# A change to a kernel

A Trainium2 kernel in raw Bass. Each change is traced through the code before it is run; then its result is given, and at the end why.

## The inputs

From the reference program:

~~~python
kernel_name = 'mk_xattn_ffn_d2_seqx_r4_4ac187'
~~~

The reference program's inputs, by name, type and shape:

~~~text
x: float32 [4, 1024, 256]
ctx_1024: float32 [4, 64, 256]
L0_xattn_conv_w: float32 [4, 256, 256]
L0_xattn_conv_b: float32 [256]
L0_ffn_routing_W: float32 [8, 256]
L0_ffn_expert_bias: float32 [8]
L0_ffn_sW1: float32 [256, 128]
L0_ffn_sb1: float32 [128]
L0_ffn_sW2: float32 [128, 256]
L0_ffn_sb2: float32 [256]
L0_ffn_rW1: float32 [8, 256, 128]
L0_ffn_rb1: float32 [8, 128]
L0_ffn_rW2: float32 [8, 128, 256]
L0_ffn_rb2: float32 [8, 256]
L1_xattn_Wq: float32 [256, 1024]
L1_xattn_bq: float32 [1024]
L1_xattn_Wk: float32 [256, 1024]
L1_xattn_bk: float32 [1024]
L1_xattn_Wv: float32 [256, 1024]
L1_xattn_bv: float32 [1024]
L1_xattn_Wo: float32 [1024, 256]
L1_xattn_bo: float32 [256]
L1_ffn_Wr: float32 [256, 8]
L1_ffn_W1: float32 [8, 256, 384]
L1_ffn_W2: float32 [8, 384, 256]
L1_ffn_W3: float32 [8, 256, 384]
~~~

## The kernel

This version passes the check below. Parts that the changes do not touch are left out, as marked.

~~~python
from contextlib import ExitStack
import numpy as np
import concourse.bass as bass
from concourse import mybir
F32 = mybir.dt.float32
F32R = mybir.dt.float32r
BF16 = mybir.dt.bfloat16
I32 = mybir.dt.int32
ALU = mybir.AluOpType
ACT = mybir.ActivationFunctionType
AX = mybir.AxisListType
P = 128
NB, T, D = 4, 1024, 256
DC = D // P
S = 64
TILES = NB * T // P
BT = T // P
BATCHES = ((0, 1, 2), (3,))
GROUPS = len(BATCHES)
G0 = [g[0] * BT for g in BATCHES]
GT = [len(g) * BT for g in BATCHES]
GM = max(GT)
E = 8
E9 = E + 1
H0, H1 = 128, 384
QT = 4
QN = QT * P
QUADS = TILES // QT
LG = 2
LT = TILES // LG
LQ = QUADS // LG
LS = 2 * LT + E
# ... lines 33 to 42 stand in the diff
CONV = 512
RATE = 4
# ... lines 45 to 51 stand in the diff
MAGIC = 1597463007.0
def build(nc, x, ctx_in, conv_w, conv_b, rout_w, rout_b, sw1, sb1, sw2, sb2, rw1, rb1, rw2, rb2,
          wq, bq, wk, bk, wv, bv, wo, bo, wr, w1, w2, w3, out):
    st = ExitStack()
    with st:
        st.enter_context(nc.allow_non_contiguous_dma(reason="bias columns and router weights, small"))
        def sb(name, shape, dt=F32, stack=st):
            return stack.enter_context(nc.sbuf_tensor(name, shape, dt))
        def sem(name):
            return st.enter_context(nc.semaphore(name))
        X = sb("X", [P, TILES, D])
        crow = sb("crow", [65, 2 * D + P])
        zero4 = sb("zero4", [P, XW])
        def carve(mem, at, n, pattern=None, **k):
            v = mem[:, at:at + n]
            return v.rearrange(pattern, **k) if pattern else v
# ... lines 68 to 72 left out
        cols = sb("cols", [P, COLS])
# ... lines 74 to 82 left out
        ta, tb, tc_ = (sb(n, [P, TILES * E]) for n in ("ta", "tb", "tc"))
        L = sb("L", [P, TILES, E])
        oh12 = sb("oh12", [P, 2, TILES, E])
        oh1, oh2 = oh12[:, 0, :, :], oh12[:, 1, :, :]
        wk12 = sb("wk12", [P, 2 * TILES * E])
# ... lines 88 to 90 left out
        hot2 = sb("hot2", [P, 2, TILES])
# ... lines 92 to 95 left out
        segm = sb("segm", [P, GROUPS, E * GM])
        segl = segm[:, 1, E * GT[1]:E * GT[1] + E * LT]
        thr = sb("thr", [P, GM])
        slotno = sb("slotno", [P, SM])
        te, ti, ones8 = (sb(n, [P, E]) for n in ("te", "ti", "ones8"))
        wt = [sb(f"wt{k}", [P, TILES]) for k in range(2)]
# ... lines 102 to 108 stand in the diff
        colb = sb("colb", [P, PAIRS])
# ... lines 110 to 115 stand in the diff
        s1 = ExitStack()
        N0 = sb("N0", [P, TILES, XW], stack=s1)
        wq_sb, wk_sb, wv_sb = (sb(n, [P, DC, NHEAD * DH], stack=s1)[:, :, :] for n in ("wq_sb", "wk_sb", "wv_sb"))
        wo_sb = sb("wo_sb", [P, PAIRS, D], stack=s1)[:, :, :]
        wqT = sb("wqT", [P, PAIRS, D], stack=s1)[:, :, :]
        kvbd = sb("kvbd", [P, 4, NB * P], stack=s1)
# ... lines 122 to 150 left out
        N = [None, sb("N1", [P, GT[1], XW])]
        B = sb("B", [P, 4096])
        s3 = ExitStack()
# ... lines 154 to 157 left out
        vraw = B[:, 0:2048].rearrange("p (m n) -> p m n", m=4)
        def pieces(v, k):
            v = v[k][:, :, :]
            return v.rearrange("p c (m n) -> p (c m) n", n=512) if v.shape[1] == DC else v.rearrange("p (m c) n -> p m (c n)", c=2)
        pr = [sb(f"pr{k}", [P, HK], stack=s3)[:, :] for k in range(2)]
        prh, prl = (sb(n, [P, HK], F32R, s3) for n in ("prh", "prl"))
# ... lines 164 to 189 stand in the diff
            u_norm q_cs
            pre_t pre_ts wqt_p wqt_sb k_p k_sb v_p v_sb a_p vw_p st_sb st_out00 st_out01 st_out02 st_out10 st_out11 st_out12 st_out20 st_out21 st_out22 st_out30 st_out31 st_out32
            b2_in b2_hi b2_lo b2_zero sw_in rw_in
            l_sa l_sb l_sc2 l_nr l_tp l_xa l_xd l_lg l_lt l_tn l_ev l_su l_hs l_sy l_xu
            f_tp f_xt f_h f_hs f_y f_ys
            l_ga l_gb
            n_r t_p xt_a xt_d ro_p ro_sb ro_t
# ... lines 197 to 203 stand in the diff
                self.eng, self.own, self.n = eng, own, 0
            def meet(self):
                self.n += 1
                self.eng.drain()
                self.eng.sem_inc(s[self.own], 1)
# ... lines 209 to 213 left out
        def _(sp):
# ... lines 215 to 219 left out
            def memory_rows(b):
# ... lines 221 to 223 left out
                sp.dma_start(N0[:, t0 + 4:t0 + 7, 0:D],
                             x[b, CONV + S:T - S, :].rearrange("(t p) d -> p t d", p=P)).then_inc(s[f"s_in{b}"], 16)
# ... lines 226 to 269 left out
            def routed_rows(g):
# ... lines 271 to 278 left out
                first, last = LS * g, LS * g + LS
                def load(j):
                    if j >= XB:
                        sp.wait_ge(s["f_ys"], j - XB + 1)
                    sp.dma_start(fx[j % XB], XS[j * P:j * P + P, :]).then_inc(s[f"xs_in{j % XB}"], 16)
                for j in range(first, first + AHEAD):
                    load(j)
                for j in range(first, last):
                    if j + AHEAD < last:
                        load(j + AHEAD)
                    sp.wait_ge(s["f_ys"], j + 1)
                    sp.dma_start(YL[g][(j - first) * P:(j - first + 1) * P, :], fy[j % YB]).then_inc(s[f"ys_out{j % YB}"], 16)
# ... lines 291 to 338 stand in the diff
                        sp.wait_ge(s["av_ld"], 8)
                    else:
# ... lines 341 to 346 stand in the diff
                        if i == 2:
                            sp.wait_ge(s["a_xu"], TILES)
                        c, e = i // 2, E // 2 * (i % 2)
                        for half, w in enumerate((w1, w3)):
                            sp.dma_start(w13l[:, c, e:e + E // 2, half * H1:half * H1 + H1].bitcast(F32),
                                         w[e:e + E // 2, c * P:c * P + P, :].rearrange("e p h -> p e h")).then_inc(s[f"w_in{i}"], 16)
                    sp.wait_ge(s["sc2"], 16 * GT[0])
                    for c in range(HC1):
# ... lines 355 to 362 stand in the diff
            po.memset(ones[:, :], 1.0)
            po.memset(sh1[:, :], 0.0)
            po.drain()
            po.affine_select(out=ident[:, :], in_=ident[:, :], compare_op=ALU.not_equal, fill=1.0,
                             base=0, pattern=[[-1, P]], channel_multiplier=1)
            po.drain()
            po.sem_inc(s["consts"], 1)
# ... lines 370 to 379 left out
            po.affine_select(out=sel, in_=sel, compare_op=ALU.not_equal, fill=1.0,
                             base=P - S // RATE, pattern=[[-(S // RATE), NB], [-1, P]], channel_multiplier=1)
# ... lines 382 to 384 left out
            po.sem_inc(s["consts"], 1)
# ... lines 386 to 389 left out
            po.sem_inc(s["b2_zero"], 1)
# ... lines 391 to 397 left out
            po.memset(N0[:, :, D:XW], 0.0)
            po.memset(upper[:, :], 0.0)
            po.memset(ones_b[:, :], 1.0)
            po.memset(ones8[:, :], 1.0)
            po.memset(segm[:, :, :], 1.0)
# ... lines 403 to 408 stand in the diff
            po.drain()
            for g in range(GROUPS):
                po.memset(segm[:, g, 0:E * GT[g]].rearrange("p (e t) -> p e t", e=E)[:, :, 0:1], 0.0)
            po.memset(segl.rearrange("p (e t) -> p e t", e=E)[:, :, 0:1], 0.0)
            po.affine_select(out=upper[:, :], in_=upper[:, :], compare_op=ALU.is_ge, fill=1.0,
                             base=0, pattern=[[-1, P]], channel_multiplier=1)
            po.drain()
            po.sem_inc(s["consts"], 1)
# ... lines 417 to 424 left out
            def send_rows(g):
                po.wait_ge(s[f"zeroed{g}"], 16 * (1, PAIRS)[g])
                po.wait_ge(s["rout"], g + 1)
                half = LT // 2
# ... lines 429 to 431 left out
                for t, done in parts:
                    po.wait_ge(s[done], 16 * half * (g + 1))
# ... lines 434 to 436 left out
            def collect(b, k, t0, t1):
                if k:
                    po.wait_ge(s["l_ga"], 16 * BT * (b + 1))
                    if b:
                        po.wait_ge(s["l_gb"], 16 * BT * b)
                for t in range(t0, t1):
                    po.indirect_dma_start(
                        X[:, t, :], None, YL[b // 2], bass.IndirectOffsetOnAxis(ap=slot_y[k][:, t:t + 1], axis=0),
                        compute_op=ALU.add).then_inc(s["l_gb" if k else "l_ga"], 16)
            def routed_done(g):
                po.wait_ge(s["l_xu"], LQ * (g + 1))
                for b in range(YB):
                    po.wait_ge(s[f"ys_out{b}"], 16 * LS * (g + 1) // YB)
            for g in range(LG):
                send_rows(g)
            routed_done(0)
            for b in range(2):
# ... lines 454 to 461 stand in the diff
                raw, high, low = ((araw, Ah, Al), (vraw, Vh, Vl))[v]
                po.tensor_tensor(pieces(low, k)[:, m, :], raw[:, m, :], pieces(high, k)[:, m, :].bitcast(F32),
                                 ALU.subtract).then_inc(s["av_l"], 1)
            def scale(n):
                v = pr[n % 2].rearrange("p (h n) -> p h n", n=S)
                po.wait_ge(s["a_sm"], n + 1)
                po.tensor_tensor(v, v, sm[n % 2][:, :].rearrange("p (a b) -> p a b", b=1).to_broadcast([P, NHEAD, S]),
                                 ALU.mult).then_inc(s["a_pn"], 1)
            def scatter(g, k, t0, t1):
                for t in range(G0[g] + t0, G0[g] + t1):
                    po.indirect_dma_start(
                        XS, bass.IndirectOffsetOnAxis(ap=slot[k][:, t:t + 1], axis=0),
                        N[g][:, t - G0[g], :], None).then_inc(s[f"sc{k + 1}"], 16)
            def second(g):
# ... lines 476 to 498 stand in the diff
                for r in range(BT):
                    scale(b * BT + r)
# ... lines 501 to 504 left out
                    for _ in range(1 if 2 <= r < 6 else 3):
                        if late:
# ... lines 507 to 512 stand in the diff
            for r in range(BT):
                scale(G0[1] + r)
                if r < half:
                    scatter(0, 0, ahead + step * r, ahead + step * r + step)
# ... lines 517 to 521 left out
            for i in range(3):
                po.wait_ge(s["w_hi"], i + 1)
                low, high = (v[:, i // 2, E // 2 * (i % 2):E // 2 * (i % 2) + E // 2, :] for v in (w13l, w13h))
                po.tensor_tensor(low, low.bitcast(F32), high.bitcast(F32), ALU.subtract).then_inc(s["w_lop"], 1)
            po.wait_ge(s["sc2"], 16 * GT[0])
            po.wait_ge(s["rout"], LG + 2)
# ... lines 528 to 536 stand in the diff
            def mm(o, l, r, start, stop):
                return nc.tensor.matmul(o, l, r, start=start, stop=stop)
            pe.wait_ge(s["consts"], 1)
# ... lines 540 to 553 left out
            pe.wait_ge(s["consts"], 2)
# ... lines 555 to 683 left out
            def routed(g):
                first, last_ = LS * g, LS * g + LS
                def xpose(j):
                    pe.wait_ge(s[f"xs_in{j % XB}"], 16 * (j // XB + 1))
                    if j >= 2:
                        pe.wait_ge(s["f_xt"], j - 1)
                    for c in range(DC):
                        last = nc.tensor.transpose(bank[j % 2][:, c * P:c * P + P], fx[j % XB][:, c * P:c * P + P], ident[:, :])
                    last.then_inc(s["f_tp"], 1)
                def up(j):
                    pe.wait_ge(s["f_xt"], j + 1)
                    if j >= 2:
                        pe.wait_ge(s["f_hs"], j - 1)
                    for c in range(DC):
                        last = mm(bank[2 + j % 2][:, 0:P], fw1[j % 2][:, c * P:c * P + P], fxT[j % 2][:, c, :], c == 0, c == DC - 1)
                    last.then_inc(s["f_h"], 1)
                def down(j):
                    ex = pe.value_load(eid[0:1, j:j + 1], min_val=0, max_val=E - 1)
                    pe.wait_ge(s["f_hs"], j + 1)
                    if j >= 2:
                        pe.wait_ge(s["f_ys"], j - 1)
                    o = bank[(7, 5)[j % 2]][:, 0:D]
                    mm(o, fh[j % 2], rw2_sb[:, bass.ds(ex, 1), :].rearrange("p a n -> p (a n)"), True, False)
                    mm(o, ones_r, b2p[:, bass.ds(ex, 1), :].rearrange("p a n -> p (a n)"), False, True).then_inc(s["f_y"], 1)
# ... lines 708 to 738 left out
            def router(g):
                k0, quads, cols = G0[g] // QT, GT[g] // QT, E * GT[g]
# ... lines 741 to 775 left out
            def experts():
                def xpose(j, b, b4, early=False):
                    pe.wait_ge(s[f"xs_in{b4}"], (j - b4) * 4 + (16 + XS0))
                    if not early:
                        pe.wait_ge(s["e_xl"], j)
                    for c in range(DC):
                        last = nc.tensor.transpose(bank[0][:, c * P:c * P + P], xs[b4][:, c * P:c * P + P], ident[:, :])
                    last.then_inc(s["e_tp"], 1)
                def up(j, b, early=False):
# ... lines 785 to 795 left out
                def hpose(j, b, early=False):
                    pe.wait_ge(s["e_hg"], j + 1)
                    if not early:
                        pe.wait_ge(s["e_ht"], j - 1)
                    for c in range(HC1):
                        last = nc.tensor.transpose(bank[6 + b][:, c * P:c * P + P], hs[b][:, c * P:c * P + P], ident[:, :])
                    last.then_inc(s["e_htp"], 1)
                def down(j, b, early=False):
                    ex = pe.value_load(eid[0:1, bass.ds(j, 1)], min_val=0, max_val=E - 1)
                    pe.wait_ge(s["e_ht"], j + 1)
                    if not early:
                        pe.wait_ge(s["e_ys"], j)
                    for c in range(HC1):
                        last = mm(bank[1][:, 0:D], hT[b][:, c, :], w2_sb[:, c, bass.ds(ex, 1), :].rearrange("p a n -> p (a n)"),
                                  c == 0, c == HC1 - 1)
                    last.then_inc(s["e_y"], 1)
# ... lines 812 to 816 left out
                up(1, 1, True)
                hpose(0, 0, True)
                xpose(2, 0, 2)
                up(2, 0)
                hpose(1, 1, True)
# ... lines 822 to 842 stand in the diff
                    if not first:
                        pe.wait_ge(s["a_xl"], n)
                    for c in range(DC):
                        last = nc.tensor.transpose(bank[6][:, c * P:c * P + P], xn_a[b][:, c * P:c * P + P], ident[:, :])
                    last.then_inc(s["a_tp"], 1)
                def logits(n, b, k, early):
# ... lines 849 to 851 left out
                    for h in range(2):
                        cols = slice(512 * h, 512 * h + 512)
# ... lines 854 to 889 left out
                for b_ in BATCHES[g]:
                    k, first = b_ % 2, b_ * BT
# ... lines 892 to 934 left out
        def _(ac):
# ... lines 936 to 1017 left out
            def shared(g):
                def silu(q):
                    ac.wait_ge(s["l_su"], q + 1)
                    if q >= 2:
                        ac.wait_ge(s["l_sy"], q - 1)
                    act(hsh[q % 2], bank[2 + q % 2], ACT.Silu, bias=b1c[:, E:E9]).then_inc(s["l_hs"], 1)
# ... lines 1024 to 1038 left out
            def routed(g):
                first, last_ = LS * g, LS * g + LS
                def silu(j):
                    ac.wait_ge(s["f_h"], j + 1)
                    if j >= 2:
                        ac.wait_ge(s["f_y"], j - 1)
                    act(fh[j % 2], bank[2 + j % 2][:, 0:P], ACT.Silu, bias=fw1[j % 2][:, W1 - 1:W1]).then_inc(s["f_hs"], 1)
                def scale(j):
                    ac.wait_ge(s["f_y"], j + 1)
                    if j >= YB:
                        ac.wait_ge(s[f"ys_out{j % YB}"], 16 * (j // YB))
                    act(fy[j % YB], bank[(7, 5)[j % 2]][:, 0:D], ACT.Copy, scale=fx[j % XB][:, D:D + 1]).then_inc(s["f_ys"], 1)
# ... lines 1051 to 1123 left out
            def experts():
                def xcopy(j, b, b4, early=False, fresh=False):
                    ac.wait_ge(s["e_tp"], j + 1)
                    if not early:
                        ac.wait_ge(s["e_g"], j - 1)
                    if not fresh:
                        ac.wait_ge(s["e_ys"], j - 3)
                    act(wcol[:, b4:b4 + 1], xs[b4][:, D:D + 1], ACT.Copy)
                    act(xTh[b][:, :, :], bank[0][:, 0:D].rearrange("p (c n) -> p c n", c=DC), ACT.Copy).then_inc(s["e_xt"], 1)
                def silu(j, b, early=False):
                    ac.wait_ge(s["e_h"], j + 1)
                    if not early:
                        ac.wait_ge(s["e_htp"], j - 1)
                    act(hs[b], bank[2 + b][:, 0:H1], ACT.Silu).then_inc(s["e_hs"], 1)
# ... lines 1138 to 1145 stand in the diff
                silu(1, 1, True)
                xcopy(2, 0, 2, False, True)
                silu(2, 0)
                xcopy(3, 1, 3, False, True)
                scale(0, 0, 0, True)
# ... lines 1151 to 1170 stand in the diff
                    if not early:
                        ac.wait_ge(s["a_lg"], n - 1)
                    act(xah[b][:, :, :], bank[6][:, 0:D].rearrange("p (c n) -> p c n", c=DC), ACT.Copy).then_inc(s["a_xh"], 1)
# ... lines 1174 to 1176 left out
                def phigh(n, first):
# ... lines 1178 to 1180 left out
                    for h in range(2):
                        act(prh[:, 512 * h:512 * h + 512], bank[4 + h], ACT.Copy).then_inc(s["a_ph"], 1)
                def split_high(k, m, v):
                    raw, high = ((araw, Ah), (vraw, Vh))[v]
                    act(pieces(high, k)[:, bass.ds(m, 1), :], raw[:, bass.ds(m, 1), :], ACT.Copy).then_inc(s["av_h"], 1)
# ... lines 1186 to 1194 left out
                def step(n, r, at, first, split=None):
                    if at >= 2:
                        phigh(n + (r - 2), first)
                    if split:
                        split_high(*split, 0)
                    if at < GT[g] - 1 and not (g and at == 0):
                        xhigh(n + (r + 1), 1 - r, first and at == 0)
                    if split:
                        split_high(*split, 1)
                    expo(n + r, r)
# ... lines 1205 to 1231 left out
        def _(ve):
            meet = Marks(ve, "bar_dve").meet
            tt, ts, stt = nc.vector.tensor_tensor, nc.vector.tensor_scalar, nc.vector.scalar_tensor_tensor
            def bc(v, n):
                return v.rearrange("p (a b) -> p a b", b=1).to_broadcast([P, v.shape[1], n])
            def rep(v, n):
                return v.rearrange("p (b a) -> p b a", b=1).to_broadcast([P, n, v.shape[1]])
# ... lines 1239 to 1366 left out
            def places(n, cols, prefix, totals, tot_, inc_, cm, heads, base, nslots, at, t0, done):
                e3 = "p (e t) -> p e t"
                ta_, tb_ = ta[:, 0:cols], tb[:, 0:cols]
# ... lines 1370 to 1373 left out
                last_t = inc_.rearrange(e3, e=E)[:, :, n - 1:n]
# ... lines 1375 to 1385 left out
                tb3 = tb_.rearrange(e3, e=E)
# ... lines 1387 to 1390 left out
                wk = wk12[:, 0:2 * cols].rearrange("p (k t e) -> p k t e", k=2, e=E)
# ... lines 1392 to 1428 left out
                ve.sem_inc(s["rout"], 1)
# ... lines 1430 to 1433 left out
            def routed(g):
# ... lines 1435 to 1438 left out
                for j in range(LS * g, LS * g + LS):
# ... lines 1440 to 1451 left out
                    if g and i >= 0 and i % 4 == 0 and i < 32:
# ... lines 1453 to 1455 left out
                        tt(pieces(low, 0)[:, m, :], raw[:, m, :], pieces(high, 0)[:, m, :].bitcast(F32), ALU.subtract).then_inc(s["av_ld"], 1)
            def routed_norm(b):
                ve.wait_ge(s["l_gb"], 16 * BT * (b + 1))
# ... lines 1459 to 1469 left out
            shared_add(LQ)
            shared_add(LQ + 1)
# ... lines 1472 to 1477 stand in the diff
                ln_finish(xstats, t0, TILES, shifted=g == 0)
                if g == 0:
                    ve.wait_ge(s["consts"], 4)
                def rows_in(k):
                    for t in range(QT * k, QT * k + QT):
# ... lines 1483 to 1492 left out
                ve.wait_ge(s["ro_t"], k0 + quads)
# ... lines 1494 to 1502 left out
                tt(M3, oh1[:, 0:n, :], oh2[:, 0:n, :], ALU.add).then_inc(s["r_m"], 1)
                w0, w1_ = wt[0][:, t0:t0 + n], wt[1][:, t0:t0 + n]
                tt(w1_, m2[:, 0:n], m1[:, 0:n], ALU.subtract).then_inc(s["spa"], 1)
                ve.wait_ge(s["spd"], LG + g + 1)
                ts(w0, w1_, 1.0, None, ALU.add)
                ve.drain()
                nc.vector.reciprocal(w0, w0)
                ve.drain()
# ... lines 1511 to 1519 stand in the diff
                    tt(low, low.bitcast(F32), high.bitcast(F32), ALU.subtract).then_inc(s["w_lod"], 1)
            def experts():
                def gate(j, b):
                    ve.wait_ge(s["e_hs"], j + 1)
                    ve.wait_ge(s["e_g"], j + 1)
                    tt(hs[b], bank[4 + b][:, 0:H1], hs[b], ALU.mult).then_inc(s["e_hg"], 1)
                def hcopy(j, b, early=False):
                    ve.wait_ge(s["e_htp"], j + 1)
# ... lines 1528 to 1563 stand in the diff
                def rows_in(n, b, early):
                    if not early:
                        ve.wait_ge(s["a_tp"], n - 1)
                    ts(xn_a[b], row(X, n), meanp[:, bass.ds(n, 1)], rstd[:, bass.ds(n, 1)], ALU.subtract, ALU.mult).then_inc(s["a_xn"], 1)
                def xlow(n, b, early):
                    ve.wait_ge(s["a_xh"], n + 1)
                    if not early:
                        ve.wait_ge(s["a_lg"], n - 1)
                    tt(xal[b][:, :, :], bank[6][:, 0:D].rearrange("p (c n) -> p c n", c=DC), xah[b][:, :, :].bitcast(F32),
                       ALU.subtract).then_inc(s["a_xl"], 1)
                def shift(n, b, early):
# ... lines 1575 to 1580 left out
                    tt(pr[b].rearrange("p (h n) -> p h n", n=S), lg, bc(mx[:, :], S), ALU.subtract).then_inc(s["a_sub"], 1)
# ... lines 1582 to 1586 left out
                def plow(n, first):
                    for h in range(2):
# ... lines 1589 to 1591 left out
                        cols = slice(512 * h, 512 * h + 512)
                        last = tt(prl[:, cols], bank[4 + h], prh[:, cols].bitcast(F32), ALU.subtract)
                    last.then_inc(s["a_pl"], 1)
                def add(n):
# ... lines 1596 to 1673 left out
~~~

## The check

Each version is built for the chip and then run in the instruction-level simulator with its race detector on. The run must end, and the outputs must be finite and agree with the reference within bounds. A version can fail by a data race, a semaphore race, a deadlock, NaN or inf, wrong values, a read of memory that it has not written, or a refusal by the build. The simulator fills memory that was never written with NaN and refuses most reads of bytes that still belong to an earlier tile. The race detector takes semaphore waits and drains, with what follows from them, as order. Queue order serves between TensorE's matmuls and transposes, except in the row-tile case below; on another engine it does not order a compute instruction's write after an earlier compute instruction's read, whatever the distance. It also counts as data races, when nothing orders them, two engines on one PSUM bank and 32-partition quadrant, reads included; two matmuls from different row tiles of one tiling mode into one bank and quadrant; and two Pool instructions in which different Q7 cores both read or both write the same 16 partitions, the cores being counted from each operand's start partition. A wait on an engine's compute instruction covers its earlier compute instructions. Most reads of SBUF or PSUM bytes last written under another tensor's name are refused, padding included.

## Change 1, to the kernel above

~~~diff
--- before.py
+++ after.py
@@ -33,10 +33,13 @@
 LA = LG * LS
 HC1 = H1 // P
 XW = 260
-SLOTS = [2 * n + E for n in GT]
-SLOT0 = [sum(SLOTS[:g]) for g in range(GROUPS)]
-SM = max(SLOTS)
-SA = sum(SLOTS)
+SA = 2 * TILES + E - 1
+FULL = 2 * GT[0] - E + 1
+OPEN = 2 * GT[0] + E
+EARLY = FULL // 4 * 4
+SM = SA
+ROWS = NB * T
+MERGE = 59
 NHEAD, DH = 16, 64
 PAIRS = NHEAD // 2
 HK = NHEAD * S
@@ -45,7 +48,7 @@
 DEEP = 3
 XB, YB = 8, 4
 AHEAD = 6
-XS0, YS0 = 16 * LA // XB, 16 * LA // YB
+XS0 = 16 * LA // XB
 EPS = 1e-5
 COLS = 3 * PAIRS + E9 + DC * E
 W1 = DC * H0 + 1
@@ -102,7 +105,9 @@
         slots, slots_y = (sb(n, [P, 2, TILES], I32) for n in ("slots", "slots_y"))
         slot, slot_y = ([v[:, k, :] for k in range(2)] for v in (slots, slots_y))
         eid_f = sb("eid_f", [P, SM])
-        eid = sb("eid", [P, SA], I32)
+        eid = sb("eid", [P, LA], I32)
+        e_f, left, first_open = (sb(n, [P, E]) for n in ("e_f", "left", "first_open"))
+        opened = sb("opened", [P, 2])
         mx = sb("mx", [P, NHEAD])
         sm = [sb(f"sm{k}", [P, NHEAD]) for k in range(2)]
         xstats = sb("xstats", [P, TILES, 6])
@@ -110,6 +115,9 @@
         meanp = sb("meanp", [P, TILES])
         warm = sb("warm", [P, 8])
         minus = sb("minus", [P, 1])
+        sy = ExitStack()
+        ym = sb("ym", [P, 2, 2, QT, D], stack=sy)
+        sy.close()
         araw = sb("araw", [P, 4, HK // 2])
         small_raw = araw[0:COLS, 0, 0:P]
         Cx = araw[:, 2:4, :].rearrange("p a (b n) -> p (a b) n", n=D)
@@ -164,26 +172,28 @@
         xn_a = [sb(f"xna{k}", [P, D], stack=s3)[:, :] for k in range(2)]
         xah, xal = ([sb(f"{n}{k}", [P, DC, P], F32R, s3) for k in range(2)] for n in ("xah", "xal"))
         N[0] = sb("N0g", [P, GT[0], XW], stack=s3)
+        fill = sb("fill", [P, YB, XW], stack=s3)
         s3.close()
         w13l = sb("w13l", [P, DC, E, 2 * H1], F32R)
         w2_sb = sb("w2_sb", [P, HC1, E, D])
         w13h = sb("w13h", [P, DC, E, 2 * H1], F32R)
         xs = [carve(B, XW * k, XW) for k in range(4)]
         xTh, xTl = ([sb(f"{n}{k}", [P, DC, P], F32R) for k in range(2)] for n in ("xTh", "xTl"))
-        hs = [carve(B, 1552 + H1 * k, H1) for k in range(2)]
-        hT = [carve(B, 2320 + H1 * k, H1, "p (c n) -> p c n", c=HC1) for k in range(2)]
-        ys = [carve(B, 3088 + 256 * k, 256) for k in range(2)]
+        hs = [carve(B, 1040 + H1 * k, H1) for k in range(2)]
+        hT = [carve(B, 1808 + H1 * k, H1, "p (c n) -> p c n", c=HC1) for k in range(2)]
+        ys = [carve(B, 2576 + 256 * k, 256) for k in range(YB)]
         wcol = carve(B, 3600, 4)
+        yid = L[:, :, :].rearrange("p t e -> p (t e)").bitcast(I32)[:, 0:SA]
         xnT4 = [carve(B, 1024 * k, 1024, "p (c n) -> p c n", c=DC) for k in range(2)]
         tot = carve(B, 0, E * GM)
         inc = carve(B, 256, E * GM)
-        cmp = carve(B, 2048, SM * E)
+        cmp = carve(B, 2048, OPEN * E)
         lgT = [B[0:E, 2560 + 512 * k:3072 + 512 * k] for k in range(2)]
         psum = st.enter_context(nc.psum_tensor("psum", [P, 8, 512], F32))
         bank = [psum[:, k, :] for k in range(8)]
-        XS = nc.dram_tensor("xs_dram", [SA * P, XW], F32).ap()
+        XS = nc.dram_tensor("xs_dram", [LA * P, XW], F32).ap()
         YL = [nc.dram_tensor(f"yl_dram{g}", [LS * P, D], F32).ap() for g in range(LG)]
-        YS = [nc.dram_tensor(f"ys_dram{g}", [SLOTS[g] * P, D], F32).ap() for g in range(GROUPS)]
+        YK = nc.dram_tensor("yk_dram", [2 * ROWS + YB * P, D], F32).ap()
         AD = nc.dram_tensor("a_dram", [NB, P, DC, HK], F32).ap()
         VD = nc.dram_tensor("vw_dram", [NB, P, PAIRS, D], F32).ap()
         names = """consts ctx_in u_in x_in0 x_in1 x_in2 x_in3 s_in0 s_in1 s_in2 s_in3 wq_in kvo_in w_in0 w_in1 w_in2 w_in3 w_hi w_lop w_lod cols_in rest_in cw_in l1_in zeroed0 zeroed1
@@ -197,7 +207,7 @@
             spa spd r_m r_pt rout sc1 sc2
             xs_in0 xs_in1 xs_in2 xs_in3 xs_in4 xs_in5 xs_in6 xs_in7 e_tp e_xt e_xl e_h e_g e_hs e_hg e_htp e_ht e_y e_ys ys_out0 ys_out1 ys_out2 ys_out3
             a_in v_in av_ld av_h av_l a_xn a_tp a_xh a_xl a_lg a_sub a_ex a_sm a_pn a_ptp a_ph a_pl a_o a_xu
-            gat10 gat11 gat20 gat21 stored bar_pe bar_act bar_dve bar_sp""".split()
+            xs_fill y_in0 y_in1 y_out0 y_out1 y_out2 y_out3 m_add stored bar_pe bar_act bar_dve bar_sp""".split()
         s = {n: sem(n) for n in names}
         class Marks:
             def __init__(self, eng, own):
@@ -291,48 +301,59 @@
             for g in range(LG):
                 routed_rows(g)
             meet()
-            def store_rows(g):
-                half = GT[g] // 2
-                for part in range(2):
-                    sp.wait_ge(s[f"gat2{part}"], 8 * (G0[g] + GT[g]))
-                    t0, t1 = G0[g] + half * part, G0[g] + half * part + half
-                    for b in BATCHES[g]:
-                        a, z = max(t0, b * BT), min(t1, b * BT + BT)
-                        if a < z:
-                            o = out[b, (a - b * BT) * P:(z - b * BT) * P, :].rearrange("(t p) d -> p t d", p=P)
-                            sp.dma_start(o, X[:, a:z, :]).then_inc(s["stored"], 16)
             def experts():
-                def load(j, b, g, early=False):
+                def load(j, b, early=False):
                     if not early:
-                        sp.wait_ge(s["e_xt"], j - 3)
+                        sp.wait_ge(s["e_xl"], j - 3)
                     sp.dma_start(xs[b], XS[bass.ds(j * P, P), :]).then_inc(s[f"xs_in{b}"], 16)
-                def store(j, b, g):
-                    sp.wait_ge(s["e_ys"], j + 1)
-                    sp.dma_start(YS[g][bass.ds((j + (-SLOT0[g])) * P, P), :], ys[b]).then_inc(s[f"ys_out{b}"], 16)
-                def steps(h0, h1, g):
-                    with sp.Fori(h0, h1) as h_:
-                        i = h_ * 4
+                def loads(j0, j1):
+                    with sp.Fori(j0 // 4, j1 // 4) as h_:
                         for r in range(4):
-                            load(i + (r + 6), (r + 2) % 4, g)
-                            store(i + r, r % 2, g)
-                def step(j):
-                    if j + 6 < SA:
-                        load(j + 6, (j + 6) % 4, int(j + 6 >= SLOTS[0]))
-                    store(j, j % 2, int(j >= SLOTS[0]))
+                            load(h_ * 4 + r, r)
+                def landed(n):
+                    for r in range(YB):
+                        sp.wait_ge(s[f"y_out{r}"], 16 * len(range(r, n, YB)))
+                def both(c):
+                    if c >= 2:
+                        sp.wait_ge(s["m_add"], c - 1)
+                    for k in range(2):
+                        r0 = ROWS * k + QN * c
+                        sp.dma_start(ym[:, c % 2, k, :, :], YK[r0:r0 + QN, :].rearrange("(t p) d -> p t d", p=P)).then_inc(s[f"y_in{c % 2}"], 16)
+                def store(c):
+                    sp.wait_ge(s["m_add"], c + 1)
+                    b, t0 = c * QT // BT, c * QT
+                    sp.dma_start(out[b, (t0 - b * BT) * P:(t0 - b * BT + QT) * P, :].rearrange("(t p) d -> p t d", p=P),
+                                 X[:, t0:t0 + QT, :]).then_inc(s["stored"], 16)
                 sp.wait_ge(s["sc1"], 16 * GT[0])
                 sp.wait_ge(s["sc2"], 16 * GT[0])
-                for j in range(6):
-                    load(j, j % 4, 0, j < 4)
-                first, last = (SLOTS[0] - 6) // 4, (SA - 6) // 4
-                steps(0, first, 0)
+                for j in range(4):
+                    load(j, j, True)
+                loads(4, EARLY)
                 sp.wait_ge(s["sc1"], 16 * TILES)
                 sp.wait_ge(s["sc2"], 16 * TILES)
-                for j in range(4 * first, SLOTS[0]):
-                    step(j)
-                steps(SLOTS[0] // 4, last, 1)
-                store_rows(0)
-                for j in range(4 * last, SA):
-                    step(j)
+                loads(EARLY, OPEN)
+                quads = GT[0] // QT
+                for j in range(OPEN, MERGE + 3):
+                    load(j, j % 4)
+                landed(OPEN)
+                both(0)
+                both(1)
+                for j in range(MERGE + 3, MERGE + 7):
+                    load(j, j % 4)
+                for c in range(2, quads):
+                    both(c)
+                    store(c - 2)
+                    j = MERGE + 5 + c
+                    load(j, j % 4)
+                for j in range(MERGE + 5 + quads, SA):
+                    load(j, j % 4)
+                store(quads - 2)
+                store(quads - 1)
+                landed(SA)
+                for c in range(quads, QUADS):
+                    both(c)
+                for c in range(quads, QUADS):
+                    store(c)
             for g in range(GROUPS):
                 for b in range(1, NB) if g == 0 else ():
                     if b == 1:
@@ -341,6 +362,11 @@
                         sp.wait_ge(s["av_l"], 8 * (b - 1))
                     sp.dma_start(araw[:, :, :], AD[b].rearrange("p c (m n) -> p (c m) n", n=512)).then_inc(s["a_in"], 16)
                     sp.dma_start(vraw, VD[b].rearrange("p (m c) n -> p m (c n)", c=2)).then_inc(s["v_in"], 16)
+                    if b == 1:
+                        sp.wait_ge(s["consts"], 4)
+                    for v in ((0, 1), (2,), (3,))[b - 1]:
+                        sp.dma_start(XS[:, :].rearrange("(s v p) w -> v p s w", v=YB, p=P)[v],
+                                     fill[:, v:v + 1, :].to_broadcast([P, LA // YB, XW])).then_inc(s["xs_fill"], 16)
                 if g == GROUPS - 1:
                     sp.wait_ge(s["a_o"], TILES - BT)
                     for i in range(4):
@@ -355,8 +381,7 @@
                         sp.dma_start(w2_sb[:, c, :, :], w2[:, c * P:c * P + P, :].rearrange("e p n -> p e n")).then_inc(s["l1_in"], 16)
             meet()
             experts()
-            store_rows(1)
-            sp.wait_ge(s["stored"], 16 * (NB + 2))
+            sp.wait_ge(s["stored"], 16 * QUADS)
         @block.gpsimd
         def _(po):
             po.memset(ident[:, :], 0.0)
@@ -403,6 +428,8 @@
             po.iota(prio[:, :], pattern=[[-1, E]], base=E, channel_multiplier=0,
                     allow_small_or_imprecise_dtypes=True)
             po.iota(thr[:, :], pattern=[[P, GM]], base=0, channel_multiplier=0,
+                    allow_small_or_imprecise_dtypes=True)
+            po.iota(e_f[:, :], pattern=[[1, E]], base=0, channel_multiplier=0,
                     allow_small_or_imprecise_dtypes=True)
             po.iota(slotno[:, :], pattern=[[1, SM]], base=0, channel_multiplier=0,
                     allow_small_or_imprecise_dtypes=True)
@@ -454,8 +481,17 @@
                 for k in range(2):
                     collect(b, k, b * BT, b * BT + BT)
             after(1)
+            def numbers(g, k):
+                po.iota(N[g][:, :, D + 1], pattern=[[P, GT[g]]], base=ROWS * k + P * G0[g], channel_multiplier=1,
+                        allow_small_or_imprecise_dtypes=True)
             for g in range(GROUPS):
                 po.memset(N[g][:, :, D:XW], 0.0)
+            po.memset(fill[:, :, :], 0.0)
+            po.drain()
+            po.iota(fill[:, :, D + 1], pattern=[[P, YB]], base=2 * ROWS, channel_multiplier=1,
+                    allow_small_or_imprecise_dtypes=True)
+            for g in range(GROUPS):
+                numbers(g, 0)
             po.drain()
             po.sem_inc(s["consts"], 1)
             def split_low(k, m, v):
@@ -476,23 +512,13 @@
                 t0, n = G0[g], GT[g]
                 po.wait_ge(s["sc1"], 16 * (t0 + n))
                 po.tensor_copy(N[g][:, :, D:D + 1], wt[1][:, t0:t0 + n].rearrange("p (t a) -> p t a", a=1))
+                numbers(g, 1)
                 po.drain()
-            def gather(g):
-                for b in range(2):
-                    po.wait_ge(s[f"ys_out{b}"], 8 * (SLOT0[g] + SLOTS[g]) + YS0)
-                half = GT[g] // 2
-                for k in range(2):
-                    for part in range(2):
-                        t0 = G0[g] + half * part
-                        if k:
-                            po.wait_ge(s[f"gat1{part}"], 8 * (G0[g] + GT[g]))
-                        for t in range(t0, t0 + half):
-                            po.indirect_dma_start(
-                                X[:, t, :], None, YS[g],
-                                bass.IndirectOffsetOnAxis(ap=slot_y[k][:, t:t + 1], axis=0),
-                                compute_op=ALU.add).then_inc(s[f"gat{k + 1}{part}"], 16)
-                for part in range(2):
-                    po.wait_ge(s[f"gat2{part}"], 8 * (G0[g] + GT[g]))
+            def spread(j):
+                po.wait_ge(s["e_ys"], j + 1)
+                po.indirect_dma_start(
+                    YK, bass.IndirectOffsetOnAxis(ap=yid[:, j:j + 1], axis=0),
+                    ys[j % YB], None).then_inc(s[f"y_out{j % YB}"], 16)
             routed_done(1)
             late = [(b, k, t) for b in (2, 3) for k in range(2) for t in range(b * BT, b * BT + BT)]
             for b in BATCHES[0]:
@@ -507,6 +533,7 @@
                             b_, k_, t_ = late.pop(0)
                             collect(b_, k_, t_, t_ + 1)
             po.wait_ge(s["rout"], LG + 1)
+            po.wait_ge(s["xs_fill"], 16 * YB)
             half, step = BT // 2, 5
             ahead = GT[0] - half * step
             scatter(0, 0, 0, ahead)
@@ -528,9 +555,8 @@
             scatter(1, 0, 0, GT[1])
             second(1)
             scatter(1, 1, 0, GT[1])
-            po.wait_ge(s["sc2"], 16 * TILES)
-            gather(0)
-            gather(1)
+            for j in range(SA):
+                spread(j)
         @block.tensor
         def _(pe):
             meet = Marks(pe, "bar_pe").meet
@@ -822,21 +848,25 @@
                 xpose(3, 1, 3)
                 pe.wait_ge(s["l1_in"], 16 * HC1)
                 down(0, 0, True)
-                with pe.Fori(0, (SA - 4) // 4) as h_:
-                    i = h_ * 4
+                def step(t, r):
+                    j, b = t + (r + 3), (r + 3) % 2
+                    up(j, b)
+                    hpose(t + (r + 2), 1 - b)
+                    xpose(t + (r + 4), 1 - b, r)
+                    down(t + (r + 1), b)
+                loops = (SA - 4) // 4
+                with pe.Fori(0, loops) as h_:
                     for r in range(4):
-                        j, b = i + (r + 3), (r + 3) % 2
-                        up(j, b)
-                        hpose(i + (r + 2), 1 - b)
-                        xpose(i + (r + 4), 1 - b, r)
-                        down(i + (r + 1), b)
+                        step(h_ * 4, r)
+                for r in range(SA - 4 - 4 * loops):
+                    step(4 * loops, r)
                 z = SA - 1
-                up(z, 1)
-                hpose(z - 1, 0)
-                down(z - 2, 1)
-                hpose(z, 1)
-                down(z - 1, 0)
-                down(z, 1)
+                up(z, z % 2)
+                hpose(z - 1, 1 - z % 2)
+                down(z - 2, z % 2)
+                hpose(z, z % 2)
+                down(z - 1, 1 - z % 2)
+                down(z, z % 2)
             def attention(g, begin=True, rest=True):
                 def xpose(n, b, first):
                     pe.wait_ge(s["a_xn"], n + 1)
@@ -1138,8 +1168,8 @@
                 def scale(j, b, b4, early=False):
                     ac.wait_ge(s["e_y"], j + 1)
                     if not early:
-                        ac.wait_ge(s[f"ys_out{b}"], (j - b) * 8 + YS0)
-                    act(ys[b], bank[1][:, 0:D], ACT.Copy, scale=wcol[:, b4:b4 + 1]).then_inc(s["e_ys"], 1)
+                        ac.wait_ge(s[f"y_out{b4}"], (j - b4) * 4)
+                    act(ys[b4], bank[1][:, 0:D], ACT.Copy, scale=wcol[:, b4:b4 + 1]).then_inc(s["e_ys"], 1)
                 xcopy(0, 0, 0, True, True)
                 silu(0, 0, True)
                 xcopy(1, 1, 1, True, True)
@@ -1151,20 +1181,23 @@
                 silu(3, 1)
                 xcopy(4, 0, 0)
                 scale(1, 1, 1, True)
+                def step(i, r, early=False):
+                    silu(i + (r + 4), r % 2)
+                    xcopy(i + (r + 5), 1 - r % 2, (r + 1) % 4)
+                    scale(i + (r + 2), r % 2, (r + 2) % 4, early and r < 2)
                 loops = (SA - 5) // 4
-                with ac.Fori(0, loops) as h_:
-                    i = h_ * 4
+                for r in range(4):
+                    step(0, r, True)
+                with ac.Fori(1, loops) as h_:
                     for r in range(4):
-                        silu(i + (r + 4), r % 2)
-                        xcopy(i + (r + 5), 1 - r % 2, (r + 1) % 4)
-                        scale(i + (r + 2), r % 2, (r + 2) % 4)
+                        step(h_ * 4, r)
                 for j in range(4 * loops + 4, SA):
                     silu(j, j % 2)
                     if j + 1 < SA:
                         xcopy(j + 1, 1 - j % 2, (j + 1) % 4)
                     scale(j - 2, j % 2, (j - 2) % 4)
-                scale(SA - 2, 0, 2)
-                scale(SA - 1, 1, 3)
+                for j in (SA - 2, SA - 1):
+                    scale(j, j % 2, j % 4)
             def attention(g, begin=True, rest=True):
                 def xhigh(n, b, early):
                     ac.wait_ge(s["a_tp"], n + 1)
@@ -1472,6 +1505,99 @@
             routed(1)
             routed_norm(0)
             meet()
+            def positions(cols, n, t0):
+                wk = wk12[:, 0:2 * cols].rearrange("p (k t e) -> p k t e", k=2, e=E)
+                tt(wk, oh12[:, :, 0:n, :], tb[:, 0:cols].rearrange("p (a e t) -> p a t e", a=1, e=E).to_broadcast([P, 2, n, E]), ALU.mult)
+                ve.drain()
+                nc.vector.tensor_reduce(hot2[:, :, 0:n], wk, AX.X, ALU.add)
+                ve.drain()
+                nc.vector.tensor_copy(slots[:, :, t0:t0 + n], hot2[:, :, 0:n])
+                ve.drain()
+                ve.sem_inc(s["rout"], 1)
+            def places_full():
+                n, cols, e3 = GT[0], E * GT[0], "p (e t) -> p e t"
+                prefix, totals, tot_, inc_ = bank[4][:, 0:cols], bank[5][:, 0:cols], tot[:, 0:cols], inc[:, 0:cols]
+                ta_, tb_, cm = ta[:, 0:cols], tb[:, 0:cols], cmp[:, 0:OPEN * E].rearrange("p (j e) -> p j e", e=E)
+                ta3, tb3 = ta_.rearrange(e3, e=E), tb_.rearrange(e3, e=E)
+                past, delta, start, behind, back = (tc_[:, 0:E], tc_[:, E:2 * E], tc_[:, 2 * E:3 * E], tc_[:, 64:64 + OPEN], tc_[:, 128:128 + OPEN])
+                nc.vector.tensor_copy(tot_, totals)
+                ve.drain()
+                nc.vector.tensor_tensor_scan(inc_, segm[:, 0, 0:cols], tot_, 0.0, ALU.mult, ALU.add)
+                ve.drain()
+                last_t = inc_.rearrange(e3, e=E)[:, :, n - 1:n]
+                stt(ta3, last_t.to_broadcast([P, E, n]), float(1 - P), rep(thr[:, 0:n], E), ALU.add, ALU.is_gt)
+                tt(tb_, inc_, tot_, ALU.subtract)
+                ve.drain()
+                nc.vector.tensor_reduce(te[:, :], ta3, AX.X, ALU.add)
+                tt(tb_, prefix, tb_, ALU.add)
+                ve.drain()
+                nc.vector.tensor_tensor_scan(ti[:, :], ones8[:, :], te[:, :], 0.0, ALU.mult, ALU.add)
+                stt(left[:, :], te[:, :], float(-P), last_t.rearrange("p e a -> p (e a)"), ALU.mult, ALU.add)
+                ts(past, te[:, :], float(P), None, ALU.mult)
+                ve.drain()
+                full = ti[:, E - 1:E]
+                stt(delta, e_f[:, :], full, ti[:, :], ALU.add, ALU.subtract)
+                tt(start, ti[:, :], te[:, :], ALU.subtract)
+                tt(cm, bc(slotno[:, 0:OPEN], E), rep(ti[:, :], OPEN), ALU.is_ge)
+                ts(behind, slotno[:, 0:OPEN], full, None, ALU.subtract)
+                ts(first_open[:, :], e_f[:, :], full, float(P), ALU.add, ALU.mult)
+                ts(opened[:, 0:1], full, float(E), None, ALU.add)
+                tt(ta3, tb3, bc(past, n), ALU.is_ge)
+                ve.drain()
+                nc.vector.tensor_reduce(eid_f[:, 0:OPEN], cm, AX.X, ALU.add)
+                ts(back, behind, 0.0, float(-E), ALU.is_ge, ALU.mult)
+                stt(ta3, bc(delta, n), float(P), ta3, ALU.mult, ALU.mult)
+                stt(tb3, bc(start, n), float(P), tb3, ALU.mult, ALU.add)
+                ve.drain()
+                ts(behind, behind, 0.0, float(E - 1), ALU.max, ALU.min)
+                tt(eid_f[:, 0:OPEN], eid_f[:, 0:OPEN], back, ALU.add)
+                tt(tb_, tb_, ta_, ALU.add)
+                ve.drain()
+                tt(eid[:, 0:OPEN], eid_f[:, 0:OPEN], behind, ALU.add)
+                positions(cols, n, G0[0])
+            def rest_ahead():
+                behind, part = tc_[:, 64:64 + SA - FULL - E], tc_[:, 128:128 + SA - FULL - E]
+                ts(behind, slotno[:, FULL + E:SA], opened[:, 0:1], None, ALU.subtract)
+                ve.drain()
+                ts(part, behind, 0.0, float(E), ALU.is_lt, ALU.mult)
+                ve.drain()
+                stt(part, behind, 0.0, part, ALU.min, ALU.add)
+                ve.drain()
+            def places_rest():
+                n, cols, e3, m = GT[1], E * GT[1], "p (e t) -> p e t", SA - FULL - E
+                prefix, totals, tot_, inc_ = bank[4][:, 0:cols], bank[5][:, 0:cols], tot[:, 0:cols], inc[:, 0:cols]
+                ta_, tb_, cm = ta[:, 0:cols], tb[:, 0:cols], cmp[:, 0:m * E].rearrange("p (j e) -> p j e", e=E)
+                ta3, tb3 = ta_.rearrange(e3, e=E), tb_.rearrange(e3, e=E)
+                count, jump, behind, part = tc_[:, 0:E], tc_[:, E:2 * E], tc_[:, 64:64 + m], tc_[:, 128:128 + m]
+                nc.vector.tensor_copy(tot_, totals)
+                ve.drain()
+                nc.vector.tensor_tensor_scan(inc_, segm[:, 1, 0:cols], tot_, 0.0, ALU.mult, ALU.add)
+                ve.drain()
+                tt(count, left[:, :], inc_.rearrange(e3, e=E)[:, :, n - 1], ALU.add)
+                tt(tb_, inc_, tot_, ALU.subtract)
+                ve.drain()
+                tt(ta3, bc(count, n), rep(thr[:, 1:n + 1], E), ALU.is_gt)
+                tt(tb_, prefix, tb_, ALU.add)
+                ve.drain()
+                nc.vector.tensor_reduce(te[:, :], ta3, AX.X, ALU.add)
+                tt(tb3, tb3, bc(left[:, :], n), ALU.add)
+                ve.drain()
+                nc.vector.tensor_tensor_scan(ti[:, :], ones8[:, :], te[:, :], 0.0, ALU.mult, ALU.add)
+                ts(ta_, tb_, float(P), None, ALU.is_ge)
+                ve.drain()
+                tt(jump, ti[:, :], te[:, :], ALU.subtract)
+                tt(cm, bc(behind, E), rep(ti[:, :], m), ALU.is_ge)
+                tt(tb3, tb3, bc(first_open[:, :], n), ALU.add)
+                ve.drain()
+                stt(jump, jump, float(E - 1), e_f[:, :], ALU.add, ALU.subtract)
+                nc.vector.tensor_reduce(eid_f[:, 0:m], cm, AX.X, ALU.add)
+                ve.drain()
+                stt(ta3, bc(jump, n), float(P), ta3, ALU.mult, ALU.mult)
+                stt(eid[:, FULL + E:SA], eid_f[:, 0:m], float(E - 1), part, ALU.min, ALU.add)
+                ve.drain()
+                tt(tb_, tb_, ta_, ALU.add)
+                ve.drain()
+                positions(cols, n, G0[1])
             def router(g):
                 t0, n, k0 = G0[g], GT[g], G0[g] // QT
                 quads, cols = n // QT, E * n
@@ -1511,9 +1637,10 @@
                 tt(w1_, w1_, w0, ALU.mult)
                 ve.drain()
                 nc.vector.tensor_copy(N[g][:, :, D:D + 1], w0.rearrange("p (t a) -> p t a", a=1))
+                if g == GROUPS - 1:
+                    rest_ahead()
                 ve.wait_ge(s["r_pt"], LG + g + 1)
-                places(n, cols, bank[4][:, 0:cols], bank[5][:, 0:cols], tot[:, 0:cols], inc[:, 0:cols],
-                       cmp[:, 0:SLOTS[g] * E].rearrange("p (j e) -> p j e", e=E), segm[:, g, 0:cols], SLOT0[g] * P, SLOTS[g], SLOT0[g], t0, "rout")
+                (places_full if g == 0 else places_rest)()
                 if g == GROUPS - 1:
                     ve.wait_ge(s["w_hi"], 4)
                     low, high = (v[:, 1, E // 2:E, :] for v in (w13l, w13h))
@@ -1528,36 +1655,47 @@
                     if not early:
                         ve.wait_ge(s["e_y"], j - 1)
                     nc.vector.tensor_copy(hT[b].rearrange("p c n -> p (c n)"), bank[6 + b][:, 0:H1]).then_inc(s["e_ht"], 1)
-                def xlow(j, b, early=False):
+                def xlow(j, b, b4, early=False):
                     ve.wait_ge(s["e_xt"], j + 1)
                     if not early:
                         ve.wait_ge(s["e_g"], j - 1)
+                    nc.vector.tensor_copy(yid[:, bass.ds(j, 1)], xs[b4][:, D + 1:D + 2])
                     tt(xTl[b][:, :, :], bank[0][:, 0:D].rearrange("p (c n) -> p c n", c=DC), xTh[b][:, :, :].bitcast(F32),
                        ALU.subtract).then_inc(s["e_xl"], 1)
-                xlow(0, 0, True)
-                xlow(1, 1, True)
+                def merge(c):
+                    ve.wait_ge(s[f"y_in{c % 2}"], 16 * 2 * (c // 2 + 1))
+                    v = X[:, QT * c:QT * c + QT, :]
+                    tt(v, v, ym[:, c % 2, 0, :, :], ALU.add)
+                    ve.drain()
+                    tt(v, v, ym[:, c % 2, 1, :, :], ALU.add).then_inc(s["m_add"], 1)
+                def step(i, r, last=False):
+                    gate(i + r, r % 2)
+                    hcopy(i + (r - 1), 1 - r % 2)
+                    if not last:
+                        xlow(i + (r + 1), 1 - r % 2, (r + 1) % 4)
+                xlow(0, 0, 0, True)
+                xlow(1, 1, 1, True)
                 gate(0, 0)
                 gate(1, 1)
                 hcopy(0, 0, True)
-                xlow(2, 0)
+                xlow(2, 0, 2)
                 gate(2, 0)
                 hcopy(1, 1, True)
-                xlow(3, 1)
+                xlow(3, 1, 3)
                 gate(3, 1)
                 hcopy(2, 0)
-                xlow(4, 0)
-                with ve.Fori(2, SA // 2 - 1) as h_:
-                    i = h_ * 2
-                    for b in range(2):
-                        gate(i + b, b)
-                        hcopy(i + (b - 1), 1 - b)
-                        xlow(i + (b + 1), 1 - b)
-                gate(SA - 2, 0)
-                hcopy(SA - 3, 1)
-                xlow(SA - 1, 1)
-                gate(SA - 1, 1)
-                hcopy(SA - 2, 0)
-                hcopy(SA - 1, 1)
+                xlow(4, 0, 0)
+                with ve.Fori(1, MERGE // 4 + 1) as h_:
+                    for r in range(4):
+                        step(h_ * 4, r)
+                quads = GT[0] // QT
+                for j in range((MERGE // 4 + 1) * 4, SA):
+                    step(j // 4 * 4, j % 4, j == SA - 1)
+                    if 0 <= j - MERGE - 4 < quads:
+                        merge(j - MERGE - 4)
+                hcopy(SA - 1, (SA - 1) % 2)
+                for c in range(quads, QUADS):
+                    merge(c)
             def attention(g, begin=True, rest=True):
                 def row(v, n):
                     return v[:, bass.ds(n, 1), :].rearrange("p a n -> p (a n)")
~~~

### Trace

1. Hunks in order:
   - Constants: SA=71, FULL=41, OPEN=56, EARLY=40, ROWS=4096, MERGE=59. LA stays 80 and XS0 is 160.
   - New `e_f`, `left`, `first_open`, `opened`. `ym` sits in a closed stack under what follows. `fill` is at the end of s3.
   - `hs`, `hT` and four `ys` move in B. `yid` views L, and YK replaces YS.
   - `gat*` go; `xs_fill`, `y_in*`, `y_out*`, `m_add` come.
   - SP gets new loads, merge reads and stores, plus the fill of XS.
   - Pool writes row numbers into column D+1 and replaces `gather` by `spread`.
   - PE, ACT and DVE loops suit an odd SA. DVE gets `places_full`, `places_rest` and `merge`.

2. Slot count. Group 0 has 48 tiles' worth of rows. The sum of floors over 8 experts loses at most 7, so full lies in 41..48. Open slots are full..full+7, at most 55, inside OPEN=56. After group 1 the extra tiles number ceil(c/128)-1 per nonempty expert. Their sum is below 64-full, hence at most 63-full, and full+8+63-full = 71 = SA. The bound is tight and sufficient.

3. `places_full`. `last_t + (1-P) > 128t` counts full tiles. A rank below `past` goes to start*128+rank. Otherwise `delta` = e+full-ti moves it to (full+e)*128+rank-128*te, which is right. `eid`: j<full gives the expert; j>=full gives 8-8+clamp(j-full,0,7). Drains stand between each write and its readers, and before in-place rewrites: `back` reads `behind`, drain, then `behind` is clamped. This closes.

4. `places_rest`. m=22, slots 49..70. For j<full+8, `behind` is negative, the comparison count is 0 and `part` = behind+8 = j-full. Otherwise `part` is 0 and the count is capped at 7. Positions: residual rank r<128 gives first_open+r. Beyond that, jump = start+7-e gives (full+8+start)*128+r-128. This is correct. `thr[:, 1:n+1]` is 128..1024, covering count up to 1151.

5. `rest_ahead()` writes `tc_` before the wait on `r_pt`. Could PE still be reading it as the mask? The line that defines M3 is left out. `tc_` is F32 scratch and the mask carries its own name, but the printed lines do not settle it.

6. XS padding. The view `(s v p) w` has 20 slots for each v, and `fill` gives ids 8192+128v+p. YK has 8192+512 rows, so they fit. The four DMAs give `xs_fill` 64, the Pool wait. They are issued after `consts` 4, and Pool posts that after draining the iotas. Can SP be held before the last fill? It comes with the loads for b=3, which wait on batch 2's splits. Pool finishes those before the group 0 scatters, so no cycle appears.

7. Row ids. `numbers(g, 0)` follows the drained memset. `numbers(g, 1)` follows `po.wait_ge(s["sc1"], 16 * (t0 + n))`, so the first scatters have read N[g], and a drain precedes the second scatters. Every (k, token) row is written once. Values stay below 2^24, so float ids are exact.

8. Early loads. Slots 0..39 are read with only group 0 scattered. Group 1 writes slots from full >= 41. Slots 40 on wait for `sc1` and `sc2` at 512. Closed.

9. xs reuse. `load` waits `e_xl >= j-3`, the xlow of slot j-4, whose preceding `tensor_copy` reads D+1. ACT's `wcol` copy precedes `e_xt`, on which xlow waits. `yid[:, j]` precedes `e_xl`, then PE's up, `e_y`, `e_ys` and `spread(j)`. Disjoint columns leave no race.

10. ys reuse. scale(4) waits `y_out0 >= 16`, one spread; scale(j) waits 4(j-b4). `step(0, r, True)` skips the wait only for scales 2 and 3. Dump rows of slots j and j+4 are the same, but spread(j+4) follows `e_ys`, whose scale waited for spread(j). Increments on one `y_out` are therefore in turn. The Trainium skill says only the full 16 means landed, and these waits use whole multiples.

11. Loop ends.
    - PE: 16 trips reach up(66), xpose(67), down(64). Three remainder steps reach up(69), xpose(70), down(67). The tail handles up(70), hpose 69 and 70, down 68..70.
    - ACT: the last trip, i=60, ends with silu(67), xcopy(68), scale(65). The tail covers the rest.
    - DVE: the loop covers 4..59, then 60..70, with no xlow after 70. Parities match.

12. Does `landed(OPEN)` block the pipeline? Down(55) stands behind xpose(58); loads 0..61 are already issued. It waits 224 on each `y_out`.

13. Does the merge deadlock? SP issues both(0), both(1), loads 62..65. DVE merge(0) follows step 63, which needs load 64: issued. both(2) and load 66 need `m_add` 1. Step 65 needs load 66, after merge(1), so it is met. Load 69 needs `m_add` 4, from merge(3) after step 66, while step 68 needs that load. Load 70 follows both(5) and store(3), which need the same 4. Then both(6) and both(7) follow `landed(71)`. No cycle. `y_in` reaches 32 per pair, and both(c+2) waits for merge(c), so no other increments meet a wait.

14. Does both(0..5) read rows still being written? All group 0 rows are in slots below 56, which have landed. Later spreads write group 1 or dump rows. Closed by addresses.

15. `ym` is 4096 floats. Below it now lie araw (2048) and, with s1 closed, N1 (2080) if nothing persistent intervenes in the left-out lines. B would begin at 4128. N1's last readers are the `sc2` scatters, awaited before loads from 40; araw's readers end before the barrier. The merge reads only what DMAs wrote under `ym`, with a drain between its two adds.

16. B: xs 0..1040, hs to 1808, hT to 2576, ys to 3600, wcol to 3604. They are disjoint. `cmp` ends at 2496, below lgT at 2560.

17. `fill` lives above N0g and below the end of w13h, if the left-out s3 buffers hold the split matrices (about 29296 of 30720 floats). Writes to w13h there must already await N0g's scatters, which follow `xs_fill`. Could the early memset hit a local-layer buffer still in use? Those allocations and `after` are left out, so this is not shown. Persistent growth is about 224 bytes; the total cannot be formed.

18. Stores: eight at 16 give 128, matching `16 * QUADS`. `store(c)` waits for `m_add` c+1, and X there is final. Semaphore names number roughly 150, below the 256 on the core, of which some are reserved.

19. No printed line yields a fault. The riskiest access is SP's read of YK while later spreads fly, closed by `landed(OPEN)` and full+7 <= 55. Remaining doubt rests on `fill`'s placement, the `tc_` write before `r_pt` and unseen space. The forecast is a pass.

Verdict before the run: it passes the check (chance of passing: 73 in 100).

### Result

The version passed the check. It also gave the right result on a Trainium2 chip.

## Why change 1 passed

A near version failed with a data race:

~~~text
RaceCondition: Single-core race (core 0)
WRITE(yk_dram) without proper synchronization with prior op WRITE(yk_dram) that updates y_out1 to 224, but this WRITE only waited on y_out1 >= 208. Both are SDMA packets (numbered per (queue, engine) ring, over the whole run, in the order their producers registered them): prior is packet #249 on SWDGE queue 0 (qPoolDynamic) engine 4; current is packet #251 on SWDGE queue 0 (qPoolDynamic) engine 4: same ring (engine 4), but no packet from #249 up to (not including) #251 carries DMB or WB, and a bit on the later packet itself orders nothing before it. Remedy: DMB or WB on the earlier packet (or  [cut]
[cut]
~~~

From that version to this one:

~~~diff
--- before.py
+++ after.py
@@ -173,4 +173,5 @@
         xah, xal = ([sb(f"{n}{k}", [P, DC, P], F32R, s3) for k in range(2)] for n in ("xah", "xal"))
         N[0] = sb("N0g", [P, GT[0], XW], stack=s3)
+        fill = sb("fill", [P, YB, XW], stack=s3)
         s3.close()
         w13l = sb("w13l", [P, DC, E, 2 * H1], F32R)
@@ -193,5 +194,5 @@
         XS = nc.dram_tensor("xs_dram", [LA * P, XW], F32).ap()
         YL = [nc.dram_tensor(f"yl_dram{g}", [LS * P, D], F32).ap() for g in range(LG)]
-        YK = nc.dram_tensor("yk_dram", [2 * ROWS + P, D], F32).ap()
+        YK = nc.dram_tensor("yk_dram", [2 * ROWS + YB * P, D], F32).ap()
         AD = nc.dram_tensor("a_dram", [NB, P, DC, HK], F32).ap()
         VD = nc.dram_tensor("vw_dram", [NB, P, PAIRS, D], F32).ap()
@@ -364,7 +365,7 @@
                     if b == 1:
                         sp.wait_ge(s["consts"], 4)
-                    a, z = SA * (b - 1) // 3, SA * b // 3
-                    sp.dma_start(XS[P * a:P * z, :].rearrange("(s p) w -> p s w", p=P),
-                                 zero4[:, :].rearrange("p (a d) -> p a d", a=1).to_broadcast([P, z - a, XW])).then_inc(s["xs_fill"], 16)
+                    for v in ((0, 1), (2,), (3,))[b - 1]:
+                        sp.dma_start(XS[:, :].rearrange("(s v p) w -> v p s w", v=YB, p=P)[v],
+                                     fill[:, v:v + 1, :].to_broadcast([P, LA // YB, XW])).then_inc(s["xs_fill"], 16)
                 if g == GROUPS - 1:
                     sp.wait_ge(s["a_o"], TILES - BT)
@@ -486,7 +487,8 @@
             for g in range(GROUPS):
                 po.memset(N[g][:, :, D:XW], 0.0)
-            po.iota(zero4[:, D + 1:D + 2], pattern=[[0, 1]], base=2 * ROWS, channel_multiplier=1,
+            po.memset(fill[:, :, :], 0.0)
+            po.drain()
+            po.iota(fill[:, :, D + 1], pattern=[[P, YB]], base=2 * ROWS, channel_multiplier=1,
                     allow_small_or_imprecise_dtypes=True)
-            po.drain()
             for g in range(GROUPS):
                 numbers(g, 0)
@@ -532,5 +534,5 @@
                             collect(b_, k_, t_, t_ + 1)
             po.wait_ge(s["rout"], LG + 1)
-            po.wait_ge(s["xs_fill"], 16 * 3)
+            po.wait_ge(s["xs_fill"], 16 * YB)
             half, step = BT // 2, 5
             ahead = GT[0] - half * step
~~~

The easiest place to break was `spread`, which scatters whole 128-row slots to YK. Real rows have unique ids, but padding rows keep the id that the XS fill gave them. `spread(j)` waits only for `e_ys`, so adjacent spreads may be in flight together.

The near version gave every slot the same 128 padding ids, base `2 * ROWS` from `zero4`, with YK only P rows longer. Its message fits. `y_out1` reaches 224 at the fourteenth spread of that class, slot 53. The value 208 is what `scale(53)` waits for, `(j - b4) * 4`. A later spread therefore carried no wait for slot 53, yet wrote the same dump rows. The message names no slot.

Here `fill` has YB=4 variants, `pattern=[[P, YB]]`, and the view `(s v p) w` gives slot j variant j % 4. Adjacent slots dump to disjoint rows. Slots j and j+4 share rows, but `scale(j+4)` first waits on `y_out{b4}` for `spread(j)`, and `spread(j+4)` waits for that scale's `e_ys`. The Trainium skill's DMA page gives the rule: issue order on a queue does not order writes, the full completion count does. The message agrees: same ring, no barrier. `xs_fill` at `16 * YB` covers all four fill DMAs.

The trace in hindsight. The forecast was right. Steps 6 and 10 decided it: ids 8192+128v+p, and the chain from `spread(j)` through `y_out` and `e_ys` to `spread(j+4)`. Step 10 never spells out that neighbouring slots would collide with one dump region, and step 19 ranks the YK read as riskiest, while the near run broke on the padding writes. The bound of 71 slots, the loop ends, 224 in `landed(OPEN)` and the merge order recount correctly. Steps 5, 15 and 17 rested on left-out lines; the pass settles for the simulator that the `tc_` write, the placement of `ym` and `fill`, and the space are acceptable.

To carry over. When a scatter replaces contiguous stores, check where the padding rows land as well as the real ones: every pair of scatters that can be in flight together needs disjoint rows or a full completion wait between them.
